# Channel-mix feed-forward, Mamba selective-scan block, second channel-mix feed-forward, pipelined by chunk

A Trainium2 kernel in raw Bass, and a series of changes to it. Each change is traced through the code, then its result is given.

The sequence is cut into chunks of T = 128 positions for two batches at a time, and `run(body, eng)` walks the chunk index `it` on every engine. Each iteration has 32 steps `s`; at fixed steps it mixes the scan of chunk `it`, the preparation of chunk `it + 1` (`front`) and the second feed-forward of chunk `it - 1` (`back`). PE writes into four PSUM banks handed out in the order of `GROUPS`, and `bank_free` returns the wait for the reader of a bank's last contents. In the scan ACT makes `decay` in two slots, POOL fills the four-slot ring `h`, DVE scans it, and ACT saves the last column. `Marks` turns a name and a chunk into a semaphore count: the name's position in its list plus the chunk times the list's length.

## The inputs

The reference program's inputs, by name, type and shape:

~~~text
L0_attn_x: float32 [4, 2048, 512]
L0_attn_ln_w: float32 [512]
L0_attn_ln_b: float32 [512]
L0_attn_W_in: float32 [2048, 512]
L0_attn_W_conv: float32 [1024, 4]
L0_attn_b_conv: float32 [1024]
L0_attn_W_xproj: float32 [64, 1024]
L0_attn_W_dt: float32 [1024, 32]
L0_attn_b_dt: float32 [1024]
L0_attn_A_log: float32 [1024, 16]
L0_attn_D_skip: float32 [1024]
L0_attn_W_out: float32 [512, 1024]
L0_ffn_W_r: float32 [512, 512]
L0_ffn_W_k: float32 [512, 512]
L0_ffn_W_v: float32 [512, 512]
L0_ffn_mu_r: float32 [512]
L0_ffn_mu_k: float32 [512]
~~~

## The kernel

This version passes the check below. Parts that the changes do not touch are left out, as marked.

~~~python
from contextlib import ExitStack
import concourse.bass as bass
from concourse import mybir
ALU = mybir.AluOpType
ACT = mybir.ActivationFunctionType
F32 = mybir.dt.float32
I32 = mybir.dt.int32
P = 128
T = 128
SEG = T + 1
EPS = 1e-5
RSQRT_GUESS = 1597463007.0
NEWTON = 4
class Marks:
    def __init__(self, sem, names):
        self.sem, self.names = sem, names.split() if isinstance(names, str) else names
        assert len(set(self.names)) == len(self.names)
    def at(self, chunk, name):
        return chunk * len(self.names) + (self.names.index(name) + 1)
def due(value):
    return not isinstance(value, int) or value > 0
def build(nc, x, mu_r, mu_k, w_r, w_k, w_v, ln_w, ln_b, w_in, w_conv, b_conv, w_x, w_dt, b_dt,
          a_log, d_skip, w_out, out):
    BATCHES, L, D = x.shape
    E, NS = a_log.shape
    R = w_dt.shape[0]
    KC = w_conv.shape[1]
    B = 2
    PAIRS = BATCHES // B
    NCH = L // T * PAIRS
    W = B * T
    CT, ET = D // P, E // P
    HT = ET // 2
    TB = W // P
    NSTEP = 2 * NS
    XR = R + 2 * NS
    NEXP, NSTT = NSTEP * HT, NSTEP * TB
    RING = 4
    LAG = 2
    SAVE = 3
    BANKS = 4
    NBG = 2
    NG = NSTEP // NBG
    assert TB == 2 and CT == 4 and HT == 4 and T == P and PAIRS == 2 and R == 32 and NS == 16 and XR == 64
    with ExitStack() as ctx:
        def sb(name, shape, dt=F32):
            return ctx.enter_context(nc.sbuf_tensor(name, shape, dt))
        def ps(name, shape):
            return ctx.enter_context(nc.psum_tensor(name, shape, F32))
        def sem(name):
            return ctx.enter_context(nc.semaphore(name))
# ... lines 52 to 71 left out
        stats = [sb(f"stats{i}", [P, TB, 6]) for i in range(3)]
        mv = [sb(f"mv{i}", [P, TB, 2]) for i in range(3)]
        nv = [sb(f"nv{i}", [P, 2 * TB]) for i in range(3)]
        nt = [sb(f"nt{i}", [P, 2 * TB]) for i in range(3)]
        rs = [sb(f"rs{i}", [P, 2 * TB]) for i in range(3)]
        xn_col = sb("xn_col", [P, CT, W])
        xs_pad = sb("xs_pad", [P, 2, 2, B, T + KC - 1])
        xs_last = sb("xs_last", [P, PAIRS, ET, B, KC - 1])
        xc2 = sb("xc2", [P, ET, W])
        th = sb("th", [P, 2, 512])
        zth = sb("zth", [P, 512])
        gate = sb("gate", [P, ET, W])
        xdbl = sb("xdbl", [P, W])
        c_rows = sb("c_rows", [P, PAIRS, TB, NS])
        delta = sb("delta", [P, 2, HT, W])
        u = sb("u", [P, 2, HT, W])
        b_all = sb("b_all", [P, 2, NBG, W])
        decay = sb("decay", [P, 2, HT, B, SEG])
        h = sb("h", [P, RING, HT, B, SEG])
        state = sb("state", [P, PAIRS, NSTEP, HT, B])
        y_rows = sb("y_rows", [P, 2, TB, 512])
        b_dram = nc.dram_tensor("b_scratch", (NCH, NS * W), F32).ap()
# ... lines 94 to 109 left out
        f_dve = [Marks(sem(f"ffn{i}_dve"), "st0 st1 mv0 mv1 ln0 ln1 xk0 xk1 xk2 xk3 "
                       "xr0 xr1 xr2 xr3 g0 g1 o0 o1") for i in range(2)]
        f_pool = [Marks(sem(f"ffn{i}_pool"), ["v"] + newton) for i in range(2)]
        m_pe = Marks(sem("mamba_pe"), "T0 T1 xs0 xs1 xs2 xs3 xp")
        m_act = Marks(sem("mamba_act"), "xn0 xn1 xn2 xn3 raw0 lead0 last0 tapa0 tapb0 "
                      "raw1 lead1 last1 tapa1 tapb1 th0 raw2 lead2 last2 tapa2 tapb2 th1 "
                      "raw3 lead3 last3 tapa3 tapb3 th2 th3 xp")
        taps = [f"c{q}{c}" for q in range(KC - 1) for c in "ab"]
        m_dve = Marks(sem("mamba_dve"), ["st0", "st1", "mv0", "mv1", "ln0", "ln1", "in0", "in1"] + [
            t for do in "t0 t1 s0 s1 t2 t3 s2 s3".split()
            for t in ([q + do[1] for q in taps] if do[0] == "t" else ["silu" + do[1]])])
        m_pool = Marks(sem("mamba_pool"), ["v", "v2"] + newton + ["res"])
        h_pe = Marks(sem("half_pe"), "C dt0_0 dt0_1 sd0_0 sd0_1 dt1_0 dt1_1 sd1_0 sd1_1")
        h_act = Marks(sem("half_act"), ["C"] + [
            f"{q}{hf}" for hf in range(2)
            for q in ("xa", "xb", "xc", "xd", "abs", "exp", "ln", "da", "db", "dc", "dd", "ya", "yb")])
        h_dve = Marks(sem("half_dve"), "delta0 delta1")
        h_pool = Marks(sem("half_pool"), "u0 u1")
        z_pe = Marks(sem("gate_pe"), "0 1 2 3")
        z_act = Marks(sem("gate_act"), "0 1 2 3")
# ... lines 130 to 132 left out
        GROUPS = [("f0T0", 1, f_act[0], "xn0"), ("f0T1", 1, f_act[0], "xn1"),
# ... lines 134 to 138 left out
                  ("dt1_1", 0, h_act, "xd1"), ("f0v1", 1, f_dve[0], "g1"),
                  ("o0", -1, y_dve, "x0"), ("o1", -1, y_dve, "x1"),
                  ("z2", 0, z_dve, "2"), ("z3", 0, z_dve, "3"),
                  ("mT0", 1, m_act, "xn1"), ("mT1", 1, m_act, "xn3"),
                  ("sd1_0", 0, h_act, "ya1"), ("sd1_1", 0, h_act, "yb1"),
                  ("xs0", 1, m_act, "tapb0"), ("xs1", 1, m_act, "tapb1"),
                  ("f1T0", -1, f_act[1], "xn0"), ("f1T1", -1, f_act[1], "xn1"),
                  ("xs2", 1, m_act, "tapb2"), ("xs3", 1, m_act, "tapb3"),
                  ("f1k0", -1, f_act[1], "rel0"), ("f1k1", -1, f_act[1], "rel1"),
                  ("xp", 1, m_act, "xp"), ("f1r0", -1, f_act[1], "th0"), ("C", 1, h_act, "C"),
                  ("dt0_0", 1, h_act, "xb0"), ("dt0_1", 1, h_act, "xd0"),
                  ("f1r1", -1, f_act[1], "th1"),
                  ("f1v0", -1, f_dve[1], "g0"), ("f1v1", -1, f_dve[1], "g1"),
                  ("YT0", 0, y_dve, "g0"), ("YT1", 0, y_dve, "g1"),
                  ("sd0_0", 1, h_act, "ya0"), ("sd0_1", 1, h_act, "yb0")]
        SLOTS = -(-len(GROUPS) // BANKS) * BANKS
        NUMBER = {g[0]: n for n, g in enumerate(GROUPS)}
        def bank(group):
            return mm[:, NUMBER[group] % BANKS, :]
        def bank_free(it, group):
            n = NUMBER[group] - BANKS
            while True:
                if n < 0:
                    n, it = n + SLOTS, it - 1
                if n < len(GROUPS):
                    _, off, marks, name = GROUPS[n]
                    if not isinstance(it, int) or 0 <= it + off < NCH:
                        return marks.sem, marks.at(it + off, name)
                if it < -2:
                    return None
                n -= BANKS
        def soft(hf):
            return u[:, 0, :, :].rearrange("p e w -> p (e w)") if hf == 0 else \
                ffn_row[1][:, :, :].rearrange("p b d -> p (b d)")
        def mix(i, q):
            return ffn_mix[i if q == 1 else 1 - i]
        def col3(t):
            return t.rearrange("p (b t) -> p b t", b=B)
        def fcol(i, ct, lo):
            return ffn_col[i][:, ct, :].rearrange("p (b s) -> p b s", b=B)[:, :, lo:lo + T]
        def run(body, eng):
            for it in (-2, -1, 0, 1):
                body(it, it % PAIRS)
            with eng.Fori(1, NCH // PAIRS - 1) as turn:
                for pair in range(PAIRS):
                    body(turn * PAIRS + pair, pair)
            for it in (NCH - 2, NCH - 1, NCH):
                body(it, it % PAIRS)
        def has(it, off):
            return not isinstance(it, int) or 0 <= it + off < NCH
# ... lines 189 to 191 left out
            def rows_of(dram, k, pair, tb):
                return dram[B * pair + tb, bass.ds((k - pair) * (T // PAIRS), T), :]
# ... lines 194 to 252 left out
        def _(pe):
# ... lines 254 to 266 left out
            def ffn_turn(it, i, k):
                pe.wait_ge(f_dve[i].sem, f_dve[i].at(k, "ln1"))
                turn_rows(it, i, f"f{i}", ffn_row[i], f_pe[i], k, None)
            def ffn_r(it, i, k, tb):
                pe.wait_ge(f_dve[i].sem, f_dve[i].at(k, "xr3"))
                if free := bank_free(it, f"f{i}r{tb}"):
                    pe.wait_ge(*free)
                for ct in range(CT):
                    last = pe.matmul(bank(f"f{i}r{tb}"), mix(i, 0)[:, ct, tb * P:(tb + 1) * P],
                                     wr_sb[:, ct, :], start=ct == 0, stop=ct == CT - 1)
                last.then_inc(f_pe[i].sem, 1)
            def ffn_k(it, i, k, j):
                pe.wait_ge(f_dve[i].sem, f_dve[i].at(k, "xk3"))
                if free := bank_free(it, f"f{i}k{j}"):
                    pe.wait_ge(*free)
                o = bank(f"f{i}k{j}").rearrange("p (c w) -> p c w", c=2)
                for c in range(2):
                    dt = 2 * j + c
                    for ct in range(CT):
                        last = pe.matmul(o[:, c, :], wk_sb[:, ct, dt * P:(dt + 1) * P],
                                         mix(i, 1)[:, ct, :], start=ct == 0, stop=ct == CT - 1)
                last.then_inc(f_pe[i].sem, 1)
            def ffn_v(it, i, k, tb):
                pe.wait_ge(f_act[i].sem, f_act[i].at(k, "sq1"))
                if free := bank_free(it, f"f{i}v{tb}"):
                    pe.wait_ge(*free)
                for ct in range(CT):
                    last = pe.matmul(bank(f"f{i}v{tb}"), ffn_col[i][:, ct, tb * P:(tb + 1) * P],
                                     wv_sb[:, ct, :], start=ct == 0, stop=ct == CT - 1)
                last.then_inc(f_pe[i].sem, 1)
            def mamba_turn(it, k):
                pe.wait_ge(m_dve.sem, m_dve.at(k, "in1"))
                turn_rows(it, 0, "m", ffn_row[0], m_pe, k, None)
            def project(it, group, e0, marks):
                if free := bank_free(it, group):
                    pe.wait_ge(*free)
                o = bank(group).rearrange("p (c w) -> p c w", c=2)
                for c in range(2):
                    for ct in range(CT):
                        last = pe.matmul(o[:, c, :], win_sb[:, ct, e0 + c * P:e0 + (c + 1) * P],
                                         xn_col[:, ct, :], start=ct == 0, stop=ct == CT - 1)
                last.then_inc(marks.sem, 1)
            def xs(it, k, j):
                pe.wait_ge(m_act.sem, m_act.at(k, "xn3"))
                project(it, f"xs{j}", 2 * j * P, m_pe)
            def z(it, j):
                project(it, f"z{j}", E + 2 * j * P, z_pe)
            def xproj(it, k, part):
                pe.wait_ge(m_dve.sem, m_dve.at(k, f"silu{2 * part + 1}"))
                if part == 0:
                    if free := bank_free(it, "xp"):
                        pe.wait_ge(*free)
                for et in range(HT * part, HT * part + HT):
                    last = pe.matmul(bank("xp")[0:XR, 0:W], wx_sb[:, et, :], xc2[:, et, :],
                                     start=et == 0, stop=et == ET - 1)
                if part == 1:
                    last.then_inc(m_pe.sem, 1)
            def turn_c(it, k):
                pe.wait_ge(m_act.sem, m_act.at(k, "xp"))
                if free := bank_free(it, "C"):
                    pe.wait_ge(*free)
                for tb in range(TB):
                    last = pe.transpose(bank("C")[:, tb * P:(tb + 1) * P],
                                        xdbl[:, tb * P:(tb + 1) * P], ident[:, :])
                last.then_inc(h_pe.sem, 1)
            def dt_proj(it, hf, j):
                if free := bank_free(it, f"dt{hf}_{j}"):
                    pe.wait_ge(*free)
                o = bank(f"dt{hf}_{j}").rearrange("p (c w) -> p c w", c=2)
                for c in range(2):
                    et = HT * hf + 2 * j + c
                    last = pe.matmul(o[:, c, :], wdt_sb[:, et * P:(et + 1) * P], xdbl[:, :],
                                     start=True, stop=True)
                last.then_inc(h_pe.sem, 1)
            def turn_skip(it, k, hf, tb):
                pe.wait_ge(h_act.sem, h_act.at(k, f"dd{hf}"))
                if free := bank_free(it, f"sd{hf}_{tb}"):
                    pe.wait_ge(*free)
                for e in range(HT):
                    last = pe.transpose(bank(f"sd{hf}_{tb}")[:, e * P:(e + 1) * P],
                                        ffn_mix[1][:, e, tb * P:(tb + 1) * P], ident[:, :])
                last.then_inc(h_pe.sem, 1)
            def turn_y(it, k, j):
                hf = j // 2
                if due(count := NSTT * k + TB * NS * (hf + 1)):
                    pe.wait_ge(y_added, count)
                if free := bank_free(it, f"YT{j}"):
                    pe.wait_ge(*free)
                o = bank(f"YT{j}").rearrange("p (c w) -> p c w", c=2)
                for c in range(2):
                    e = 2 * (j % 2) + c
                    for tb in range(TB):
                        last = pe.transpose(o[:, c, tb * P:(tb + 1) * P],
                                            y_rows[:, hf, tb, e * P:(e + 1) * P], ident[:, :])
                last.then_inc(y_pe.sem, 1)
            def out_proj(it, k, tb, part):
                if part == 0:
# ... lines 364 to 385 left out
            def body(it, pair):
                scan, front, back = has(it, 0), has(it, 1), has(it, -1)
                f, b = it + 1, it - 1
                for s in range(NSTEP):
# ... lines 390 to 417 left out
                    if front and s in (15, 16):
                        xs(it, f, s - 15)
                    if back and s == 17:
                        ffn_turn(it, 1, b)
                    if front and s in (18, 19):
                        xs(it, f, s - 16)
                    if back and s in (20, 21):
                        ffn_k(it, 1, b, s - 20)
                    if front:
                        if s in (22, 23):
                            xproj(it, f, s - 22)
                    if back and s == 24:
                        ffn_r(it, 1, b, 0)
                    if front and s == 25:
                        turn_c(it, f)
                    if front and s == 26:
                        dt_proj(it, 0, 0)
                        dt_proj(it, 0, 1)
                    if back:
                        if s == 26:
                            ffn_r(it, 1, b, 1)
                        if s in (27, 28):
                            ffn_v(it, 1, b, s - 27)
                    if scan and s == 30:
                        turn_y(it, it, 0)
# ... lines 443 to 448 left out
        def _(act):
# ... lines 450 to 456 left out
            def ffn_columns(i, k, pair):
# ... lines 458 to 461 left out
                for j in range(2):
                    act.wait_ge(f_pe[i].sem, f_pe[i].at(k, f"T{j}"))
                    for_j = ffn_col[i][:, 2 * j:2 * j + 2, :].rearrange("p c (b s) -> p (c b) s", b=B)
                    act.activation(for_j[:, :, 1:SEG],
                                   bank(f"f{i}T{j}").rearrange("p (q t) -> p q t", t=T),
                                   ACT.Copy).then_inc(f_act[i].sem, 1)
                both = ffn_col[i][:, :, :].rearrange("p c (b s) -> p (c b) s", b=B)
                last = ffn_last[i][:, pair, :, :].rearrange("p c b -> p (c b)").unsqueeze(2)
# ... lines 470 to 497 left out
            def ffn_tanh(i, k, tb):
                act.wait_ge(f_pe[i].sem, f_pe[i].at(k, f"r{tb}"))
                act.activation(ffn_row[i][:, tb, :], bank(f"f{i}r{tb}"), ACT.Tanh,
                               scale=0.5).then_inc(f_act[i].sem, 1)
            def ffn_relu2(i, k, j):
                act.wait_ge(f_pe[i].sem, f_pe[i].at(k, f"k{j}"))
                act.wait_ge(f_dve[i].sem, f_dve[i].at(k, "xr3"))
                o = ffn_col[i][:, 2 * j:2 * j + 2, 0:W]
                act.activation(o, bank(f"f{i}k{j}").rearrange("p (c w) -> p c w", c=2),
                               ACT.Relu).then_inc(f_act[i].sem, 1)
                act.wait_ge(f_act[i].sem, f_act[i].at(k, f"rel{j}"))
                act.activation(o, o, ACT.Square).then_inc(f_act[i].sem, 1)
            def mamba_columns(k):
                if due(count := z_pe.at(k - 1, "3")):
                    act.wait_ge(z_pe.sem, count)
                for ct in range(CT):
                    if ct % 2 == 0:
                        act.wait_ge(m_pe.sem, m_pe.at(k, f"T{ct // 2}"))
                    act.activation(xn_col[:, ct, :], bank(f"mT{ct // 2}")[:, (ct % 2) * W:(ct % 2 + 1) * W],
                                   ACT.Identity, scale=vec[:, 4, ct:ct + 1],
                                   bias=vec[:, 5, ct:ct + 1]).then_inc(m_act.sem, 1)
            def conv_start(k, j, pair):
                act.wait_ge(m_pe.sem, m_pe.at(k, f"xs{j}"))
                if j >= 2:
                    act.wait_ge(m_dve.sem, m_dve.at(k, f"c2b{j - 2}"))
                else:
                    if due(count := m_dve.at(k - 1, f"c2b{j + 2}")):
                        act.wait_ge(m_dve.sem, count)
                pad = xs_pad[:, j % 2, :, :, :].rearrange("p c b s -> p (c b) s")
                hist = xs_last[:, pair, 2 * j:2 * j + 2, :, :].rearrange("p c b s -> p (c b) s")
                src = bank(f"xs{j}")
                act.activation(pad[:, :, KC - 1:], src.rearrange("p (q t) -> p q t", t=T),
                               ACT.Copy).then_inc(m_act.sem, 1)
                if due(count := m_act.at(k - 1, f"last{j}")):
                    act.wait_ge(m_act.sem, count)
                act.activation(pad[:, :, 0:KC - 1], hist, ACT.Copy).then_inc(m_act.sem, 1)
                act.wait_ge(m_act.sem, m_act.at(k, f"lead{j}"))
                act.activation(hist, pad[:, :, T:T + KC - 1], ACT.Copy).then_inc(m_act.sem, 1)
                if due(count := h_pool.at(k - 1, "u1")):
                    act.wait_ge(h_pool.sem, count)
                if due(count := h_act.at(k - 1, "dd1")):
                    act.wait_ge(h_act.sem, count)
                for c in range(2):
                    et = 2 * j + c
                    act.activation(xc2[:, et, :], src[:, c * W:(c + 1) * W], ACT.Identity,
                                   scale=conv_sb[:, et, KC - 1:KC],
                                   bias=evec[:, 0, et:et + 1]).then_inc(m_act.sem, 1)
            def conv_tanh(k, j):
                act.wait_ge(m_dve.sem, m_dve.at(k, f"c2b{j}"))
                if due(count := m_dve.at(k, f"silu{j - 2}") if j >= 2 else m_dve.at(k - 1, f"silu{j + 2}")):
                    act.wait_ge(m_dve.sem, count)
                act.activation(th[:, j % 2, :], xc2[:, 2 * j:2 * j + 2, :].rearrange("p c w -> p (c w)"),
                               ACT.Tanh, scale=0.5).then_inc(m_act.sem, 1)
            def x_rows(k):
                act.wait_ge(m_pe.sem, m_pe.at(k, "xp"))
                if due(count := h_pe.at(k - 1, "dt1_1")):
                    act.wait_ge(h_pe.sem, count)
                if due(count := 16 * k):
                    act.wait_ge(b_stored, count)
                act.activation(xdbl[0:XR, :], bank("xp")[0:XR, 0:W], ACT.Copy,
                               scale=xscale[:, 0:1]).then_inc(m_act.sem, 1)
            def keep_c(k, pair):
                act.wait_ge(h_pe.sem, h_pe.at(k, "C"))
                if due(count := NSTT * (k - 1)):
                    act.wait_ge(y_added, count)
                act.activation(c_rows[:, pair, :, :],
                               bank("C").rearrange("p (q c) -> p q c", c=P)[:, 0:TB, R + NS:XR],
                               ACT.Copy).then_inc(h_act.sem, 1)
            def softplus_x(k, hf, j):
                if j == 0:
                    if due(count := NEXP * (k - 1) + NEXP // 2 * (hf + 1)):
                        act.wait_ge(decay_done, count)
                act.wait_ge(h_pe.sem, h_pe.at(k, f"dt{hf}_{j}"))
                for e in (2 * j, 2 * j + 1):
                    act.activation(delta[:, hf, e, :], bank(f"dt{hf}_{j}")[:, (e % 2) * W:(e % 2 + 1) * W],
                                   ACT.Identity,
                                   bias=evec[:, 1, HT * hf + e:HT * hf + e + 1]).then_inc(h_act.sem, 1)
            def softplus_exp(k, hf):
                if hf == 0:
                    if due(count := 2 * NSTEP * (k - 1) + NSTEP):
                        act.wait_ge(dbx_done, count)
                else:
                    if due(count := f_dve[1].at(k - 2, "o1")):
                        act.wait_ge(f_dve[1].sem, count)
                    if due(count := h_dve.at(k - 1, "delta1")):
                        act.wait_ge(h_dve.sem, count)
                act.wait_ge(h_act.sem, h_act.at(k, f"xd{hf}"))
                act.activation(soft(hf), delta[:, hf, :, :].rearrange("p e w -> p (e w)"),
                               ACT.Abs).then_inc(h_act.sem, 1)
                act.wait_ge(h_act.sem, h_act.at(k, f"abs{hf}"))
                act.activation(soft(hf), soft(hf), ACT.Exp, scale=-1.0).then_inc(h_act.sem, 1)
            def softplus_ln(k, hf):
                act.wait_ge(h_act.sem, h_act.at(k, f"exp{hf}"))
                act.activation(soft(hf), soft(hf), ACT.Ln, bias=1.0).then_inc(h_act.sem, 1)
            def skip_columns(k, hf, fronted=True):
                if hf == 0:
                    act.wait_ge(f_pe[0].sem, f_pe[0].at(k, "r1"))
                    if due(count := f_pe[1].at(k - 2, "k1")):
                        act.wait_ge(f_pe[1].sem, count)
                    if due(count := h_pe.at(k - 1, "sd1_1")):
                        act.wait_ge(h_pe.sem, count)
                else:
                    if fronted:
                        act.wait_ge(f_pe[0].sem, f_pe[0].at(k + 1, "r1"))
                    act.wait_ge(h_pe.sem, h_pe.at(k, "sd0_1"))
                for e in range(HT):
                    et = HT * hf + e
                    act.activation(ffn_mix[1][:, e, :], xc2[:, et, :], ACT.Copy,
                                   scale=evec[:, 3, et:et + 1]).then_inc(h_act.sem, 1)
            def skip_rows(k, hf, tb):
                act.wait_ge(h_pe.sem, h_pe.at(k, f"sd{hf}_{tb}"))
                if due(count := y_pe.at(k - 1, f"T{2 * hf + 1}")):
                    act.wait_ge(y_pe.sem, count)
                act.activation(y_rows[:, hf, tb, :], bank(f"sd{hf}_{tb}"), ACT.Copy).then_inc(h_act.sem, 1)
            def gate_tanh(k, j):
                act.wait_ge(z_pe.sem, z_pe.at(k, f"{j}"))
                if due(count := z_dve.at(k, "0") + j - 1):
                    act.wait_ge(z_dve.sem, count)
                act.activation(zth[:, :], bank(f"z{j}"), ACT.Tanh, scale=0.5).then_inc(z_act.sem, 1)
            def decays(it, s):
                hf, n = divmod(s, NS)
                act.wait_ge(h_dve.sem, h_dve.at(it, f"delta{hf}"))
                if due(count := NSTEP * it + s - 1):
                    act.wait_ge(scan_done, count)
                for e in range(HT):
                    act.activation(decay[:, s % 2, e, :, 1:SEG], col3(delta[:, hf, e, :]), ACT.Exp,
                                   scale=neg_a[:, HT * hf + e, n:n + 1]).then_inc(decay_done, 1)
            def save(it, s, pair):
                if due(count := NSTEP * it + s + 1):
                    act.wait_ge(scan_done, count)
                if due(count := 2 * NSTEP * it + 2 * s + 1):
                    act.wait_ge(dbx_done, count)
                act.activation(state[:, pair, s, :, :], h[:, s % RING, :, :, T], ACT.Copy).then_inc(saved, 1)
            def body(it, pair):
# ... lines 632 to 634 left out
                for s in range(NSTEP):
# ... lines 636 to 689 left out
                        if s == 22:
                            conv_start(f, 3, other)
                    if back and s == 22:
                        ffn_before(1, b, 0, scan, front)
                    if front and s in (23, 24):
                        conv_tanh(f, s - 21)
                    if back and s in (23, 24):
                        ffn_relu2(1, b, s - 23)
                    if front:
                        if s == 26:
                            x_rows(f)
                        if s == 27:
                            keep_c(f, other)
                    if back and s == 27:
                        ffn_tanh(1, b, 0)
                    if front:
                        if s == 28:
                            softplus_x(f, 0, 0)
                            softplus_x(f, 0, 1)
                        if s == 29:
                            softplus_exp(f, 0)
                    if back and s == 29:
                        ffn_tanh(1, b, 1)
                    if front:
                        if s == 30:
                            softplus_ln(f, 0)
                        if s == 31:
                            skip_columns(f, 0)
            run(body, act)
        @block.vector
        def _(dve):
            dve.memset(decay[:, :, :, :, :], 0.0).then_inc(init_dve, 1)
            dve.wait_ge(v_loaded, 16 * 9)
            dve.tensor_scalar(vec[:, 2:4, :], vec[:, 0:2, :], -1.0, 1.0, ALU.mult,
                              ALU.add).then_inc(init_dve, 1)
            dve.tensor_scalar(evec[:, 3, :], evec[:, 2, :], 0.5, None, ALU.mult).then_inc(init_dve, 1)
            dve.wait_ge(init_dve, 3)
            def norm_stats(q, marks, k, src):
                for tb in range(TB):
                    dve.bn_stats(stats[q][:, tb, :], src[:, tb, :]).then_inc(marks.sem, 1)
                for tb in range(TB):
                    dve.wait_ge(marks.sem, marks.at(k, f"st{tb}"))
                    dve.sem_inc(passed_dve, 1)
                    dve.bn_aggr(mv[q][:, tb, :], stats[q][:, tb, :]).then_inc(marks.sem, 1)
            def normalise(q, pool_marks, marks, k, src, dst, r0):
                dve.wait_ge(pool_marks.sem, pool_marks.at(k, f"y{NEWTON - 1}"))
                for tb in range(TB):
                    dve.tensor_scalar(dst[:, tb, :], src[:, tb, :], mv[q][:, tb, 0:1],
                                      rs[q][:, r0 + tb:r0 + tb + 1], ALU.subtract,
                                      ALU.mult).then_inc(marks.sem, 1)
            def ffn_stats(i, k, src):
                if due(count := f_pool[i].at(k - 1, "v")):
                    dve.wait_ge(f_pool[i].sem, count)
                norm_stats(i, f_dve[i], k, src)
            def ffn_norm(i, k, src, scanned=True):
                if i == 0:
                    if due(count := m_pe.at(k - 1, "T1")):
                        dve.wait_ge(m_pe.sem, count)
                else:
                    if due(count := f_dve[i].at(k - 1, "o1")):
# ... lines 750 to 752 left out
                normalise(i, f_pool[i], f_dve[i], k, src, ffn_row[i], 0)
            def ffn_mix_in(i, k, q):
                for ct in range(CT):
                    dve.wait_ge(f_act[i].sem, f_act[i].at(k, f"{'pr' if q == 0 else 'pk'}{ct}"))
                    m = col3(mix(i, q)[:, ct, :])
                    dve.scalar_tensor_tensor(out=m, in0=fcol(i, ct, 1), scalar=vec[:, q, ct:ct + 1],
                                             in1=m, op0=ALU.mult, op1=ALU.add).then_inc(f_dve[i].sem, 1)
            def ffn_gate(i, k, tb):
                dve.wait_ge(f_pe[i].sem, f_pe[i].at(k, f"v{tb}"))
                dve.wait_ge(f_act[i].sem, f_act[i].at(k, f"th{tb}"))
                g = ffn_row[i][:, tb, :]
                dve.scalar_tensor_tensor(out=g, in0=g, scalar=1.0, in1=bank(f"f{i}v{tb}"), op0=ALU.add,
                                         op1=ALU.mult).then_inc(f_dve[i].sem, 1)
            def ffn_add(i, k, tb, xx):
                dve.wait_ge(f_dve[i].sem, f_dve[i].at(k, f"g{tb}"))
                dve.scalar_tensor_tensor(out=xx[:, tb, :], in0=ffn_row[i][:, tb, :], scalar=0.25,
                                         in1=xx[:, tb, :], op0=ALU.mult,
                                         op1=ALU.add).then_inc(f_dve[i].sem, 1)
            def mamba_norm(k, pair):
                if due(count := y_dve.at(k - 2, "x1")):
                    dve.wait_ge(y_dve.sem, count)
                normalise(2, m_pool, m_dve, k, xin, res[:, pair, :, :], 0)
                normalise(2, m_pool, m_dve, k, xin, ffn_row[0], TB)
            def conv_taps(k, j):
                for q in range(KC - 1):
                    for c in range(2):
                        et = 2 * j + c
                        if q == 0:
                            dve.wait_ge(m_act.sem, m_act.at(k, f"tap{'ab'[c]}{j}"))
                        else:
                            dve.wait_ge(m_dve.sem, m_dve.at(k, f"c{q - 1}{'ab'[c]}{j}"))
                        o = col3(xc2[:, et, :])
                        dve.scalar_tensor_tensor(out=o, in0=xs_pad[:, j % 2, c, :, q:q + T],
                                                 scalar=conv_sb[:, et, q:q + 1], in1=o, op0=ALU.mult,
                                                 op1=ALU.add).then_inc(m_dve.sem, 1)
            def conv_silu(k, j):
                dve.wait_ge(m_act.sem, m_act.at(k, f"th{j}"))
                o = xc2[:, 2 * j:2 * j + 2, :].rearrange("p c w -> p (c w)")
                dve.scalar_tensor_tensor(out=o, in0=th[:, j % 2, :], scalar=1.0, in1=o, op0=ALU.add,
                                         op1=ALU.mult).then_inc(m_dve.sem, 1)
            def softplus_sum(k, hf):
                dve.wait_ge(h_act.sem, h_act.at(k, f"ln{hf}"))
                d = delta[:, hf, :, :].rearrange("p e w -> p (e w)")
                dve.scalar_tensor_tensor(out=d, in0=d, scalar=0.0,
                                         in1=soft(hf), op0=ALU.max,
                                         op1=ALU.add).then_inc(h_dve.sem, 1)
            def gate_silu(k, j):
                dve.wait_ge(z_act.sem, z_act.at(k, f"{j}"))
                if due(count := y_dve.at(k - 1, f"g{j}")):
                    dve.wait_ge(y_dve.sem, count)
                dve.scalar_tensor_tensor(out=gate[:, 2 * j:2 * j + 2, :].rearrange("p c w -> p (c w)"),
                                         in0=zth[:, :], scalar=1.0, in1=bank(f"z{j}"), op0=ALU.add,
                                         op1=ALU.mult).then_inc(z_dve.sem, 1)
# ... lines 806 to 819 left out
            def out_add(k, tb, pair):
                dve.wait_ge(y_pe.sem, y_pe.at(k, f"o{tb}"))
                dve.wait_ge(m_pool.sem, m_pool.at(k, "res"))
                if due(count := 16 * TB * k):
                    dve.wait_ge(out_stored, count)
                dve.scalar_tensor_tensor(out=xout[:, tb, :], in0=bank(f"o{tb}"), scalar=0.5,
                                         in1=res[:, pair, tb, :], op0=ALU.mult,
                                         op1=ALU.add).then_inc(y_dve.sem, 1)
            def scan(it, s):
                if due(count := 2 * NSTEP * it + 2 * s + 2):
                    dve.wait_ge(dbx_done, count)
# ... lines 831 to 848 left out
            def body(it, pair):
# ... lines 850 to 852 left out
                for s in range(NSTEP):
# ... lines 854 to 897 left out
                        ffn_stats(1, b, xout)
                    if scn and s in (14, 15):
                        gate_silu(it, s - 12)
                    if back and s == 16:
                        ffn_norm(1, b, xout, scn)
                    if front:
                        if s == 17:
                            conv_taps(f, 0)
                        if s == 18:
                            conv_taps(f, 1)
                        if s == 19:
                            conv_silu(f, 0)
                    if back and s == 19:
                        ffn_mix_in(1, b, 1)
                    if back and s == 21:
                        ffn_mix_in(1, b, 0)
                    if front:
                        if s == 20:
                            conv_silu(f, 1)
                            conv_taps(f, 2)
                        if s == 21:
                            conv_taps(f, 3)
                        if s == 22:
                            conv_silu(f, 2)
                        if s == 23:
                            conv_silu(f, 3)
                    if ahead and s == 25:
                        dve.wait_ge(x_loaded, (it + 3) * (16 * TB))
                        ffn_stats(0, it + 2, xin)
                    if front and s == 29:
                        softplus_sum(f, 0)
                    if back:
                        if s == 28:
                            ffn_gate(1, b, 0)
                        if s == 29:
                            ffn_gate(1, b, 1)
                            ffn_add(1, b, 0, xout)
                            ffn_add(1, b, 1, xout)
                    if ahead and s == 30:
# ... lines 937 to 939 left out
        def _(pool):
# ... lines 941 to 958 left out
            def rsqrt(q, marks, k, n):
# ... lines 960 to 962 left out
                pool.tensor_scalar(y.bitcast(I32), v.bitcast(I32), -0.5, RSQRT_GUESS, ALU.mult,
                                   ALU.add).then_inc(marks.sem, 1)
                before = "guess"
                for i in range(NEWTON):
# ... lines 967 to 976 left out
            def ffn_rstd(i, k):
                if due(count := f_dve[i].at(k - 1, "ln1")):
                    pool.wait_ge(f_dve[i].sem, count)
                pool.wait_ge(f_dve[i].sem, f_dve[i].at(k, "mv1"))
                pool.sem_inc(passed_pool, 1)
                pool.tensor_scalar(nv[i][:, 0:TB], mv[i][:, :, 1], 1.0, EPS, ALU.mult,
                                   ALU.add).then_inc(f_pool[i].sem, 1)
                rsqrt(i, f_pool[i], k, TB)
            def mamba_rstd(k):
                if due(count := m_dve.at(k - 1, "in1")):
                    pool.wait_ge(m_dve.sem, count)
                pool.wait_ge(m_dve.sem, m_dve.at(k, "mv1"))
                pool.sem_inc(passed_pool, 1)
                pool.tensor_scalar(nv[2][:, 0:TB], mv[2][:, :, 1], 1.0, EPS, ALU.mult,
                                   ALU.add).then_inc(m_pool.sem, 1)
                pool.tensor_scalar(nv[2][:, TB:2 * TB], mv[2][:, :, 1], 1.0 + EPS, EPS * EPS, ALU.mult,
                                   ALU.add).then_inc(m_pool.sem, 1)
                rsqrt(2, m_pool, k, 2 * TB)
            def make_res(k, pair):
                pool.wait_ge(m_dve.sem, m_dve.at(k, "ln1"))
                pool.tensor_tensor(res[:, pair, :, :], res[:, pair, :, :], xin[:, :, :], ALU.add).then_inc(m_pool.sem, 1)
            def make_u(k, hf):
                pool.wait_ge(h_dve.sem, h_dve.at(k, f"delta{hf}"))
                pool.wait_ge(m_dve.sem, m_dve.at(k, "silu3"))
                if hf == 1:
                    if due(count := y_pe.at(k - 1, "o1")):
                        pool.wait_ge(y_pe.sem, count)
                pool.tensor_tensor(u[:, hf, :, :], delta[:, hf, :, :], xc2[:, HT * hf:HT * (hf + 1), :],
                                   ALU.mult).then_inc(h_pool.sem, 1)
            def products(it, s, pair):
                hf, n = divmod(s, NS)
                if due(count := NSTT * it + TB * (s - RING + 1)):
                    pool.wait_ge(h_turned, count)
                    pool.sem_inc(passed_pool, 1)
                if due(count := NSTEP * it + s - RING + 1):
                    pool.wait_ge(saved, count)
                    pool.sem_inc(passed_pool, 1)
                pool.tensor_copy(h[:, s % RING, :, :, 0], state[:, pair, s, :, :]).then_inc(dbx_done, 1)
                j = s // NBG
                if s % NBG == 0:
                    pool.wait_ge(b_loaded[j % 2], it * (16 * NG // 2) + 16 * (j // 2 + 1))
                if n == 0:
                    pool.wait_ge(h_pool.sem, h_pool.at(it, f"u{hf}"))
                bb = b_all[:, j % 2, s % NBG, :].rearrange("p (b t) -> p b t", b=B)
                pool.tensor_tensor(h[:, s % RING, :, :, 1:SEG],
                                   u[:, hf, :, :].rearrange("p e (b t) -> p e b t", b=B),
                                   bb.unsqueeze(1).broadcast_to([P, HT, B, T]),
                                   ALU.mult).then_inc(dbx_done, 1)
            def body(it, pair):
                scn, front, back, ahead = has(it, 0), has(it, 1), has(it, -1), has(it, 2)
                f, b = it + 1, it - 1
                for s in range(NSTEP):
# ... lines 1029 to 1031 left out
                        mamba_rstd(f)
                    if scn and s == 14:
                        make_u(it, 1)
                    if back and s == 15:
                        ffn_rstd(1, b)
                    if front and s == 18:
                        make_res(f, (pair + 1) % PAIRS)
                    if ahead and s == 27:
                        ffn_rstd(0, it + 2)
                    if front and s == 31:
                        make_u(f, 0)
            run(body, pool)
def kernel(L0_attn_x, L0_attn_ln_w, L0_attn_ln_b, L0_attn_W_in, L0_attn_W_conv, L0_attn_b_conv,
           L0_attn_W_xproj, L0_attn_W_dt, L0_attn_b_dt, L0_attn_A_log, L0_attn_D_skip, L0_attn_W_out,
           L0_ffn_W_r, L0_ffn_W_k, L0_ffn_W_v, L0_ffn_mu_r, L0_ffn_mu_k):
    import numpy as np
    import concourse.bacc as bacc
    from concourse.bass_utils import run_bass_kernel_spmd
    def by_tile(v):
        return np.asarray(v).reshape(-1, P).T
    arrays = {
        "x": L0_attn_x, "mu_r": by_tile(L0_ffn_mu_r), "mu_k": by_tile(L0_ffn_mu_k),
        "w_r": np.asarray(L0_ffn_W_r).T, "w_k": np.asarray(L0_ffn_W_k).T,
        "w_v": np.asarray(L0_ffn_W_v).T, "ln_w": by_tile(L0_attn_ln_w), "ln_b": by_tile(L0_attn_ln_b),
        "w_in": np.asarray(L0_attn_W_in).T, "w_conv": L0_attn_W_conv, "b_conv": by_tile(L0_attn_b_conv),
        "w_x": np.asarray(L0_attn_W_xproj).T, "w_dt": np.asarray(L0_attn_W_dt).T,
        "b_dt": by_tile(L0_attn_b_dt), "a_log": L0_attn_A_log, "d_skip": by_tile(L0_attn_D_skip),
        "w_out": np.asarray(L0_attn_W_out).T,
    }
    arrays = {f"in_{n}": np.ascontiguousarray(a) for n, a in arrays.items()}
    nc = bacc.Bacc("TRN2", target_bir_lowering=False, num_devices=1)
    args = [nc.dram_tensor(n, a.shape, mybir.dt.from_np(a.dtype), kind="ExternalInput").ap()
            for n, a in arrays.items()]
    out = nc.dram_tensor("out_0", tuple(L0_attn_x.shape), F32, kind="ExternalOutput").ap()
    build(nc, *args, out)
    r = run_bass_kernel_spmd(nc, [arrays], core_ids=[0])
    return r.results[0]["out_0"]
~~~

## The check

Each version is built for the chip and then run in the instruction-level simulator with its race detector on. The run must end, and the outputs must be finite and agree with the reference within bounds. A version can fail by a data race (a PSUM bank conflict among them), a semaphore race, a deadlock, NaN or inf, wrong values, a read of memory that it has not written, or a refusal by the build. The simulator fills memory that was never written with NaN and refuses most reads of bytes that still belong to an earlier tile.

## Change 1, to the kernel above

~~~diff
--- before.py
+++ after.py
@@ -924,7 +924,7 @@
                     if ahead and s == 25:
                         dve.wait_ge(x_loaded, (it + 3) * (16 * TB))
                         ffn_stats(0, it + 2, xin)
-                    if front and s == 29:
+                    if front and s == 27:
                         softplus_sum(f, 0)
                     if back:
                         if s == 28:
@@ -1014,7 +1014,7 @@
                 pool.tensor_copy(h[:, s % RING, :, :, 0], state[:, pair, s, :, :]).then_inc(dbx_done, 1)
                 j = s // NBG
                 if s % NBG == 0:
-                    pool.wait_ge(b_loaded[j % 2], it * (16 * NG // 2) + 16 * (j // 2 + 1))
+                    pool.wait_ge(b_loaded[j % 2], it * (16 * 4) + 16 * (j // 2 + 1))
                 if n == 0:
                     pool.wait_ge(h_pool.sem, h_pool.at(it, f"u{hf}"))
                 bb = b_all[:, j % 2, s % NBG, :].rearrange("p (b t) -> p b t", b=B)
@@ -1038,7 +1038,7 @@
                         make_res(f, (pair + 1) % PAIRS)
                     if ahead and s == 27:
                         ffn_rstd(0, it + 2)
-                    if front and s == 31:
+                    if front and s == 29:
                         make_u(f, 0)
             run(body, pool)
 def kernel(L0_attn_x, L0_attn_ln_w, L0_attn_ln_b, L0_attn_W_in, L0_attn_W_conv, L0_attn_b_conv,
~~~

The change moves `softplus_sum(f, 0)` from step 29 to 27 and `make_u(f, 0)` from step 31 to 29, and writes the per-iteration term of the `b_loaded` wait in `products` as `16 * 4`. Two things are to be checked: whether ACT can reach `softplus_ln(f, 0)` at step 30 while DVE waits at step 27, and whether the `b_loaded` count covers the load of the `b_all` slot being read.

`softplus_sum(f, 0)` waits for `h_act.at(k, "ln0")`. `h_act` has 27 names and `ln0` is the eighth, so at `it` = 0, with f = 1, the count is 35. `softplus_exp` at step 29 brings the semaphore to 34; the 35th increment belongs to `softplus_ln(f, 0)`, in the closing lines of ACT's step 30. Ahead of them in that step stands `decays(0, 30)`, which refills slot 0 of `decay` and waits for `NSTEP * it + s - 1` = 29 on `scan_done`. At one count per scan, 29 is `scan(0, 28)`. DVE issues that scan at step 28, behind `softplus_sum` at step 27. DVE waits for ACT's `Ln`, ACT waits for DVE's scan, and neither moves.

In `products`, `NG` is 16, so slot `j % 2` takes eight loads of 16 per iteration, 128 counts; `it * (16 * 4)` advances by 64. At `it` = 1, j = 0 asks for 80, which chunk 0's loads already passed, so the load is not covered. At `it` = 0 the term is zero, so the deadlock is met first.

Verdict: it deadlocks.

Result: the version deadlocked.

~~~text
DeadlockException: Deadlock detected!
simulate(): machine quiescent with 10 timeline(s) still parked — deadlock:
  Core 0: DVE waits for ACT, ACT waits for DVE.
  The program has branches, so an instruction said to be still to come may never run.
  Core 0: DVE is stuck at I-9326 (TensorScalarPtr, kernel.py:796): half_act (Sem132) is 34 and must be >= 35. ACT I-5741 (Activation, kernel.py:591) would add 1, but comes 7 instructions after I-5733, where ACT is stuck; 127 more instructions would add to it.
  Core 0: ACT is stuck at I-5733 (Activation, kernel.py:623): scan_done (Sem115) is 28 and must be >= 29. DVE I-9329 (TensorScalarPtr, kernel.py:834) would add 1, but comes 2 instructions after I-9326, where DVE is stuck; 163 more instructions would add to it.
[cut]
~~~

## Change 2, to the kernel above

~~~diff
--- before.py
+++ after.py
@@ -116,8 +116,7 @@
                       "raw3 lead3 last3 tapa3 tapb3 th2 th3 xp")
         taps = [f"c{q}{c}" for q in range(KC - 1) for c in "ab"]
         m_dve = Marks(sem("mamba_dve"), ["st0", "st1", "mv0", "mv1", "ln0", "ln1", "in0", "in1"] + [
-            t for do in "t0 t1 s0 s1 t2 t3 s2 s3".split()
-            for t in ([q + do[1] for q in taps] if do[0] == "t" else ["silu" + do[1]])])
+            t for j in range(4) for t in [f"{q}{j}" for q in taps] + [f"silu{j}"]])
         m_pool = Marks(sem("mamba_pool"), ["v", "v2"] + newton + ["res"])
         h_pe = Marks(sem("half_pe"), "C dt0_0 dt0_1 sd0_0 sd0_1 dt1_0 dt1_1 sd1_0 sd1_1")
         h_act = Marks(sem("half_act"), ["C"] + [
@@ -145,7 +144,7 @@
                   ("f1T0", -1, f_act[1], "xn0"), ("f1T1", -1, f_act[1], "xn1"),
                   ("xs2", 1, m_act, "tapb2"), ("xs3", 1, m_act, "tapb3"),
                   ("f1k0", -1, f_act[1], "rel0"), ("f1k1", -1, f_act[1], "rel1"),
-                  ("xp", 1, m_act, "xp"), ("f1r0", -1, f_act[1], "th0"), ("C", 1, h_act, "C"),
+                  ("xp", 1, m_act, "xp"), ("C", 1, h_act, "C"), ("f1r0", -1, f_act[1], "th0"),
                   ("dt0_0", 1, h_act, "xb0"), ("dt0_1", 1, h_act, "xd0"),
                   ("f1r1", -1, f_act[1], "th1"),
                   ("f1v0", -1, f_dve[1], "g0"), ("f1v1", -1, f_dve[1], "g1"),
~~~

The change lists the `m_dve` marks as taps then silu for each `j`, and places `C` before `f1r0` in `GROUPS`, with the instruction order of every engine unchanged. Two things are to be checked: whether every `m_dve` count waited on is reachable and covers its producer in DVE's issue order, and whether `bank_free` still protects each bank when PE issues `f1r0` before `C`.

DVE issues taps 0, taps 1, `silu0`, `silu1`, taps 2, taps 3, `silu2`, `silu3`, six taps each. After eight norm marks these are increments 9 to 36. The new names put `c2b1` at 21, which is `silu0`'s increment, and `c2b3` at 35, which is `silu2`'s. `silu0` needs `th0` and `silu2` needs `th2`; `m_act` lists them ahead of `th1` and `th3`, so both counts arrive and cover the taps. Inside taps 1 and 3 each `m_dve` wait rises by one, to an increment already issued: `c1a1` waits for 16, given by `c0b1`. `silu0` is now named 15, but `conv_tanh(k, 2)` also waits for `c2b2` at 28, past 21. `silu2` is now named 29, but `conv_tanh(k + 1, 0)`, which waits for it, also waits for its own chunk's `c2b0`, past `silu2`'s increment 35. `silu1` and `silu3` stay at 22 and 36.

With `xp` as entry n, `C` is n + 1 and `f1r0` is n + 2. One bank holds `xs3`, `C`, `f1r1`, issued at PE's steps 19, 25, 26. Another holds `f1k0`, `f1r0`, `f1v0`, at 20, 24, 27. Within each bank the table follows the issue order, so `bank_free` names the true predecessor. `f1r0` at step 24 now waits for `rel0`, which ACT gives at step 23 from `f1k0` of PE's step 20 and `xr3` of DVE's step 21.

Verdict: it passes the check.

Result: the version passed the check.

## Change 3, on top of change 2

~~~diff
--- before.py
+++ after.py
@@ -78,7 +78,7 @@
         xs_pad = sb("xs_pad", [P, 2, 2, B, T + KC - 1])
         xs_last = sb("xs_last", [P, PAIRS, ET, B, KC - 1])
         xc2 = sb("xc2", [P, ET, W])
-        th = sb("th", [P, 2, 512])
+        th = sb("th", [P, 512])
         zth = sb("zth", [P, 512])
         gate = sb("gate", [P, ET, W])
         xdbl = sb("xdbl", [P, W])
@@ -310,16 +310,14 @@
                 project(it, f"xs{j}", 2 * j * P, m_pe)
             def z(it, j):
                 project(it, f"z{j}", E + 2 * j * P, z_pe)
-            def xproj(it, k, part):
-                pe.wait_ge(m_dve.sem, m_dve.at(k, f"silu{2 * part + 1}"))
-                if part == 0:
-                    if free := bank_free(it, "xp"):
-                        pe.wait_ge(*free)
-                for et in range(HT * part, HT * part + HT):
+            def xproj(it, k):
+                pe.wait_ge(m_dve.sem, m_dve.at(k, "silu3"))
+                if free := bank_free(it, "xp"):
+                    pe.wait_ge(*free)
+                for et in range(ET):
                     last = pe.matmul(bank("xp")[0:XR, 0:W], wx_sb[:, et, :], xc2[:, et, :],
                                      start=et == 0, stop=et == ET - 1)
-                if part == 1:
-                    last.then_inc(m_pe.sem, 1)
+                last.then_inc(m_pe.sem, 1)
             def turn_c(it, k):
                 pe.wait_ge(m_act.sem, m_act.at(k, "xp"))
                 if free := bank_free(it, "C"):
@@ -423,13 +421,13 @@
                     if back and s in (20, 21):
                         ffn_k(it, 1, b, s - 20)
                     if front:
-                        if s in (22, 23):
-                            xproj(it, f, s - 22)
+                        if s == 23:
+                            xproj(it, f)
+                        if s == 24:
+                            turn_c(it, f)
                     if back and s == 24:
                         ffn_r(it, 1, b, 0)
                     if front and s == 25:
-                        turn_c(it, f)
-                    if front and s == 26:
                         dt_proj(it, 0, 0)
                         dt_proj(it, 0, 1)
                     if back:
@@ -543,9 +541,9 @@
                                    bias=evec[:, 0, et:et + 1]).then_inc(m_act.sem, 1)
             def conv_tanh(k, j):
                 act.wait_ge(m_dve.sem, m_dve.at(k, f"c2b{j}"))
-                if due(count := m_dve.at(k, f"silu{j - 2}") if j >= 2 else m_dve.at(k - 1, f"silu{j + 2}")):
-                    act.wait_ge(m_dve.sem, count)
-                act.activation(th[:, j % 2, :], xc2[:, 2 * j:2 * j + 2, :].rearrange("p c w -> p (c w)"),
+                if j >= 1:
+                    act.wait_ge(m_dve.sem, m_dve.at(k, f"silu{j - 1}"))
+                act.activation(th[:, :], xc2[:, 2 * j:2 * j + 2, :].rearrange("p c w -> p (c w)"),
                                ACT.Tanh, scale=0.5).then_inc(m_act.sem, 1)
             def x_rows(k):
                 act.wait_ge(m_pe.sem, m_pe.at(k, "xp"))
@@ -695,25 +693,23 @@
                     if back and s in (23, 24):
                         ffn_relu2(1, b, s - 23)
                     if front:
+                        if s == 25:
+                            x_rows(f)
                         if s == 26:
-                            x_rows(f)
-                        if s == 27:
                             keep_c(f, other)
+                            softplus_x(f, 0, 0)
                     if back and s == 27:
                         ffn_tanh(1, b, 0)
                     if front:
+                        if s == 27:
+                            softplus_x(f, 0, 1)
+                            softplus_exp(f, 0)
                         if s == 28:
-                            softplus_x(f, 0, 0)
-                            softplus_x(f, 0, 1)
-                        if s == 29:
-                            softplus_exp(f, 0)
-                    if back and s == 29:
+                            softplus_ln(f, 0)
+                    if back and s == 28:
                         ffn_tanh(1, b, 1)
-                    if front:
-                        if s == 30:
-                            softplus_ln(f, 0)
-                        if s == 31:
-                            skip_columns(f, 0)
+                    if front and s == 30:
+                        skip_columns(f, 0)
             run(body, act)
         @block.vector
         def _(dve):
@@ -787,7 +783,7 @@
             def conv_silu(k, j):
                 dve.wait_ge(m_act.sem, m_act.at(k, f"th{j}"))
                 o = xc2[:, 2 * j:2 * j + 2, :].rearrange("p c w -> p (c w)")
-                dve.scalar_tensor_tensor(out=o, in0=th[:, j % 2, :], scalar=1.0, in1=o, op0=ALU.add,
+                dve.scalar_tensor_tensor(out=o, in0=th[:, :], scalar=1.0, in1=o, op0=ALU.add,
                                          op1=ALU.mult).then_inc(m_dve.sem, 1)
             def softplus_sum(k, hf):
                 dve.wait_ge(h_act.sem, h_act.at(k, f"ln{hf}"))
@@ -903,27 +899,26 @@
                         if s == 17:
                             conv_taps(f, 0)
                         if s == 18:
+                            conv_silu(f, 0)
                             conv_taps(f, 1)
                         if s == 19:
-                            conv_silu(f, 0)
+                            conv_silu(f, 1)
                     if back and s == 19:
                         ffn_mix_in(1, b, 1)
-                    if back and s == 21:
-                        ffn_mix_in(1, b, 0)
                     if front:
                         if s == 20:
-                            conv_silu(f, 1)
                             conv_taps(f, 2)
                         if s == 21:
+                            conv_silu(f, 2)
                             conv_taps(f, 3)
                         if s == 22:
-                            conv_silu(f, 2)
-                        if s == 23:
                             conv_silu(f, 3)
+                    if back and s == 22:
+                        ffn_mix_in(1, b, 0)
                     if ahead and s == 25:
                         dve.wait_ge(x_loaded, (it + 3) * (16 * TB))
                         ffn_stats(0, it + 2, xin)
-                    if front and s == 29:
+                    if front and s == 27:
                         softplus_sum(f, 0)
                     if back:
                         if s == 28:
@@ -1037,7 +1032,7 @@
                         make_res(f, (pair + 1) % PAIRS)
                     if ahead and s == 27:
                         ffn_rstd(0, it + 2)
-                    if front and s == 31:
+                    if front and s == 29:
                         make_u(f, 0)
             run(body, pool)
 def kernel(L0_attn_x, L0_attn_ln_w, L0_attn_ln_b, L0_attn_W_in, L0_attn_W_conv, L0_attn_b_conv,
~~~

The change reduces `th` to one buffer, merges `xproj` into one call, and reschedules the conv, softplus and `ffn_mix_in(1, b, 0)` steps. Two things are to be checked: whether `conv_tanh` overwrites `th` only after the previous `conv_silu` has read it, and whether the waits among `conv_silu(f, 3)`, `ffn_mix_in(1, b, 0)`, `ffn_relu2` and `conv_tanh(f, 3)` form no cycle.

DVE issues taps 0, `silu0`, taps 1, `silu1`, taps 2, `silu2`, taps 3, `silu3`, the order of the `m_dve` names. `conv_tanh(k, j)` waits for `silu{j - 1}` when j >= 1. For j = 0 its wait on `c2b0`, count 36k + 14, lies past `silu3` of chunk k - 1 at 36k. The single `th` is read before each rewrite.

At `it` = 1 both `front` and `back` hold, with f = 2 and b = 0. DVE's step 22 runs `conv_silu(f, 3)` and, behind it, `ffn_mix_in(1, b, 0)`. The first waits for `th3`, count 2 * 29 + 28 = 86 on `m_act`, which `conv_tanh(f, 3)` gives at ACT's step 24. In step 23 ACT has `conv_tanh(f, 2)`, which gives 85, and then `ffn_relu2(1, b, 0)`, which waits for `xr3`, count 14 on `f_dve[1]`. `ffn_mix_in(1, b, 1)` left that semaphore at 10; the four `xr` increments come from `ffn_mix_in(1, b, 0)`, which DVE reaches only after `conv_silu(f, 3)`. DVE waits for ACT's step 24, and ACT in step 23 waits for DVE.

Verdict: it deadlocks.

Result: the version deadlocked.

~~~text
DeadlockException: Deadlock detected!
simulate(): machine quiescent with 12 timeline(s) still parked — deadlock:
  Core 0: DVE waits for ACT, ACT waits for DVE.
  The program has branches, so an instruction said to be still to come may never run.
  Core 0: DVE is stuck at I-9709 (TensorScalarPtr, kernel.py:786): mamba_act (Sem128) is 85 and must be >= 86. ACT I-6137 (Activation, kernel.py:546) would add 1, but comes 10 instructions after I-6123, where ACT is stuck; 88 more instructions would add to it.
  Core 0: ACT is stuck at I-6123 (Activation, kernel.py:503): ffn1_dve (Sem124) is 10 and must be >= 14. DVE I-9711 (TensorScalarPtr, kernel.py:753) would add 1, but comes 1 instruction after I-9709, where DVE is stuck; 97 more instructions would add to it.
[cut]
~~~

## Change 4, on top of change 2

~~~diff
--- before.py
+++ after.py
@@ -78,7 +78,7 @@
         xs_pad = sb("xs_pad", [P, 2, 2, B, T + KC - 1])
         xs_last = sb("xs_last", [P, PAIRS, ET, B, KC - 1])
         xc2 = sb("xc2", [P, ET, W])
-        th = sb("th", [P, 2, 512])
+        th = sb("th", [P, 512])
         zth = sb("zth", [P, 512])
         gate = sb("gate", [P, ET, W])
         xdbl = sb("xdbl", [P, W])
@@ -310,16 +310,14 @@
                 project(it, f"xs{j}", 2 * j * P, m_pe)
             def z(it, j):
                 project(it, f"z{j}", E + 2 * j * P, z_pe)
-            def xproj(it, k, part):
-                pe.wait_ge(m_dve.sem, m_dve.at(k, f"silu{2 * part + 1}"))
-                if part == 0:
-                    if free := bank_free(it, "xp"):
-                        pe.wait_ge(*free)
-                for et in range(HT * part, HT * part + HT):
+            def xproj(it, k):
+                pe.wait_ge(m_dve.sem, m_dve.at(k, "silu3"))
+                if free := bank_free(it, "xp"):
+                    pe.wait_ge(*free)
+                for et in range(ET):
                     last = pe.matmul(bank("xp")[0:XR, 0:W], wx_sb[:, et, :], xc2[:, et, :],
                                      start=et == 0, stop=et == ET - 1)
-                if part == 1:
-                    last.then_inc(m_pe.sem, 1)
+                last.then_inc(m_pe.sem, 1)
             def turn_c(it, k):
                 pe.wait_ge(m_act.sem, m_act.at(k, "xp"))
                 if free := bank_free(it, "C"):
@@ -423,13 +421,13 @@
                     if back and s in (20, 21):
                         ffn_k(it, 1, b, s - 20)
                     if front:
-                        if s in (22, 23):
-                            xproj(it, f, s - 22)
+                        if s == 23:
+                            xproj(it, f)
+                        if s == 24:
+                            turn_c(it, f)
                     if back and s == 24:
                         ffn_r(it, 1, b, 0)
                     if front and s == 25:
-                        turn_c(it, f)
-                    if front and s == 26:
                         dt_proj(it, 0, 0)
                         dt_proj(it, 0, 1)
                     if back:
@@ -543,9 +541,9 @@
                                    bias=evec[:, 0, et:et + 1]).then_inc(m_act.sem, 1)
             def conv_tanh(k, j):
                 act.wait_ge(m_dve.sem, m_dve.at(k, f"c2b{j}"))
-                if due(count := m_dve.at(k, f"silu{j - 2}") if j >= 2 else m_dve.at(k - 1, f"silu{j + 2}")):
-                    act.wait_ge(m_dve.sem, count)
-                act.activation(th[:, j % 2, :], xc2[:, 2 * j:2 * j + 2, :].rearrange("p c w -> p (c w)"),
+                if j >= 1:
+                    act.wait_ge(m_dve.sem, m_dve.at(k, f"silu{j - 1}"))
+                act.activation(th[:, :], xc2[:, 2 * j:2 * j + 2, :].rearrange("p c w -> p (c w)"),
                                ACT.Tanh, scale=0.5).then_inc(m_act.sem, 1)
             def x_rows(k):
                 act.wait_ge(m_pe.sem, m_pe.at(k, "xp"))
@@ -695,25 +693,23 @@
                     if back and s in (23, 24):
                         ffn_relu2(1, b, s - 23)
                     if front:
+                        if s == 25:
+                            x_rows(f)
                         if s == 26:
-                            x_rows(f)
-                        if s == 27:
                             keep_c(f, other)
+                            softplus_x(f, 0, 0)
                     if back and s == 27:
                         ffn_tanh(1, b, 0)
                     if front:
+                        if s == 27:
+                            softplus_x(f, 0, 1)
+                            softplus_exp(f, 0)
                         if s == 28:
-                            softplus_x(f, 0, 0)
-                            softplus_x(f, 0, 1)
-                        if s == 29:
-                            softplus_exp(f, 0)
-                    if back and s == 29:
+                            softplus_ln(f, 0)
+                    if back and s == 28:
                         ffn_tanh(1, b, 1)
-                    if front:
-                        if s == 30:
-                            softplus_ln(f, 0)
-                        if s == 31:
-                            skip_columns(f, 0)
+                    if front and s == 30:
+                        skip_columns(f, 0)
             run(body, act)
         @block.vector
         def _(dve):
@@ -787,7 +783,7 @@
             def conv_silu(k, j):
                 dve.wait_ge(m_act.sem, m_act.at(k, f"th{j}"))
                 o = xc2[:, 2 * j:2 * j + 2, :].rearrange("p c w -> p (c w)")
-                dve.scalar_tensor_tensor(out=o, in0=th[:, j % 2, :], scalar=1.0, in1=o, op0=ALU.add,
+                dve.scalar_tensor_tensor(out=o, in0=th[:, :], scalar=1.0, in1=o, op0=ALU.add,
                                          op1=ALU.mult).then_inc(m_dve.sem, 1)
             def softplus_sum(k, hf):
                 dve.wait_ge(h_act.sem, h_act.at(k, f"ln{hf}"))
@@ -903,27 +899,28 @@
                         if s == 17:
                             conv_taps(f, 0)
                         if s == 18:
+                            conv_silu(f, 0)
                             conv_taps(f, 1)
                         if s == 19:
-                            conv_silu(f, 0)
+                            conv_silu(f, 1)
                     if back and s == 19:
                         ffn_mix_in(1, b, 1)
                     if back and s == 21:
                         ffn_mix_in(1, b, 0)
                     if front:
                         if s == 20:
-                            conv_silu(f, 1)
                             conv_taps(f, 2)
                         if s == 21:
+                            conv_silu(f, 2)
                             conv_taps(f, 3)
                         if s == 22:
-                            conv_silu(f, 2)
-                        if s == 23:
                             conv_silu(f, 3)
+                    if back and s == 22:
+                        ffn_mix_in(1, b, 0)
                     if ahead and s == 25:
                         dve.wait_ge(x_loaded, (it + 3) * (16 * TB))
                         ffn_stats(0, it + 2, xin)
-                    if front and s == 29:
+                    if front and s == 27:
                         softplus_sum(f, 0)
                     if back:
                         if s == 28:
@@ -1037,7 +1034,7 @@
                         make_res(f, (pair + 1) % PAIRS)
                     if ahead and s == 27:
                         ffn_rstd(0, it + 2)
-                    if front and s == 31:
+                    if front and s == 29:
                         make_u(f, 0)
             run(body, pool)
 def kernel(L0_attn_x, L0_attn_ln_w, L0_attn_ln_b, L0_attn_W_in, L0_attn_W_conv, L0_attn_b_conv,
~~~

The change reduces `th` to one buffer, merges `xproj`, moves the conv and softplus steps earlier, and adds an `ffn_mix_in(1, b, 0)` call at step 22 beside the one at step 21. Two things are to be checked: whether `conv_tanh` writes `th` only after the previous `conv_silu` has read it, and whether `ffn_mix[0]` contents and `f_dve[1]` increments per chunk match what their consumers expect.

DVE's taps and silus now alternate as the `m_dve` names do. `conv_tanh` waits for `silu{j - 1}`, and for j = 0 `c2b0` at 36k + 14 lies past the earlier chunk's `silu3` at 36k. The single `th` is safe.

`f_dve[1]` has `xr0` to `xr3` at 11 to 14. The `ffn_mix_in(1, b, 0)` of step 21 gives these; the one of step 22 adds four increments that no name stands for and a second sum into `ffn_mix[0]`. `ffn_relu2` waits for 14, so step 21 alone lets ACT overwrite `ffn_col[1]`, which the second call still reads.

At `it` = 1 DVE leaves `conv_silu(f, 3)` on `th3`, which ACT gives at step 24 just before `ffn_relu2(1, b, 1)`. ACT's `Relu` then writes `ffn_col[1][:, 2:4, 0:W]` while the second call reads `fcol(i, ct, 1)` for ct = 2, waiting only on `pr2`, met earlier. Nothing orders the two: a race on `ffn_col[1]`. It precedes the other faults: ct = 0 and 1 are ordered by `th3`, though they read squared data, and `ffn_r` follows `turn_c`, which waits for ACT's step 25.

Verdict: it fails with a data race.

Result: the version failed with a data race.

~~~text
RaceCondition: Single-core race (core 0)
READ(ffn_col1) without proper synchronization with prior op WRITE(ffn_col1) which is Activation instruction #501, but this READ is only synchronized with Activation instructions through #500.
Prior Instruction I-6140 : ACT Activation wait:S[ffn1_dve]>=14 out=[dt.float32@ffn_col1_set+516:[[1032, 128], [258, 2], [1, 256]]] in=[dt.float32@mm_set+512:[[2048, 128], [1, 512]], 0, 1, 0] func=ActivationFunctionType.Relu  update:S[ffn1_act]++1
[cut]
~~~

## Change 5, on top of change 2

~~~diff
--- before.py
+++ after.py
@@ -78,7 +78,7 @@
         xs_pad = sb("xs_pad", [P, 2, 2, B, T + KC - 1])
         xs_last = sb("xs_last", [P, PAIRS, ET, B, KC - 1])
         xc2 = sb("xc2", [P, ET, W])
-        th = sb("th", [P, 2, 512])
+        th = sb("th", [P, 512])
         zth = sb("zth", [P, 512])
         gate = sb("gate", [P, ET, W])
         xdbl = sb("xdbl", [P, W])
@@ -310,16 +310,14 @@
                 project(it, f"xs{j}", 2 * j * P, m_pe)
             def z(it, j):
                 project(it, f"z{j}", E + 2 * j * P, z_pe)
-            def xproj(it, k, part):
-                pe.wait_ge(m_dve.sem, m_dve.at(k, f"silu{2 * part + 1}"))
-                if part == 0:
-                    if free := bank_free(it, "xp"):
-                        pe.wait_ge(*free)
-                for et in range(HT * part, HT * part + HT):
+            def xproj(it, k):
+                pe.wait_ge(m_dve.sem, m_dve.at(k, "silu3"))
+                if free := bank_free(it, "xp"):
+                    pe.wait_ge(*free)
+                for et in range(ET):
                     last = pe.matmul(bank("xp")[0:XR, 0:W], wx_sb[:, et, :], xc2[:, et, :],
                                      start=et == 0, stop=et == ET - 1)
-                if part == 1:
-                    last.then_inc(m_pe.sem, 1)
+                last.then_inc(m_pe.sem, 1)
             def turn_c(it, k):
                 pe.wait_ge(m_act.sem, m_act.at(k, "xp"))
                 if free := bank_free(it, "C"):
@@ -423,13 +421,13 @@
                     if back and s in (20, 21):
                         ffn_k(it, 1, b, s - 20)
                     if front:
-                        if s in (22, 23):
-                            xproj(it, f, s - 22)
+                        if s == 23:
+                            xproj(it, f)
+                        if s == 24:
+                            turn_c(it, f)
                     if back and s == 24:
                         ffn_r(it, 1, b, 0)
                     if front and s == 25:
-                        turn_c(it, f)
-                    if front and s == 26:
                         dt_proj(it, 0, 0)
                         dt_proj(it, 0, 1)
                     if back:
@@ -543,9 +541,9 @@
                                    bias=evec[:, 0, et:et + 1]).then_inc(m_act.sem, 1)
             def conv_tanh(k, j):
                 act.wait_ge(m_dve.sem, m_dve.at(k, f"c2b{j}"))
-                if due(count := m_dve.at(k, f"silu{j - 2}") if j >= 2 else m_dve.at(k - 1, f"silu{j + 2}")):
-                    act.wait_ge(m_dve.sem, count)
-                act.activation(th[:, j % 2, :], xc2[:, 2 * j:2 * j + 2, :].rearrange("p c w -> p (c w)"),
+                if j >= 1:
+                    act.wait_ge(m_dve.sem, m_dve.at(k, f"silu{j - 1}"))
+                act.activation(th[:, :], xc2[:, 2 * j:2 * j + 2, :].rearrange("p c w -> p (c w)"),
                                ACT.Tanh, scale=0.5).then_inc(m_act.sem, 1)
             def x_rows(k):
                 act.wait_ge(m_pe.sem, m_pe.at(k, "xp"))
@@ -695,25 +693,23 @@
                     if back and s in (23, 24):
                         ffn_relu2(1, b, s - 23)
                     if front:
+                        if s == 25:
+                            x_rows(f)
                         if s == 26:
-                            x_rows(f)
-                        if s == 27:
                             keep_c(f, other)
+                            softplus_x(f, 0, 0)
                     if back and s == 27:
                         ffn_tanh(1, b, 0)
                     if front:
+                        if s == 27:
+                            softplus_x(f, 0, 1)
+                            softplus_exp(f, 0)
                         if s == 28:
-                            softplus_x(f, 0, 0)
-                            softplus_x(f, 0, 1)
-                        if s == 29:
-                            softplus_exp(f, 0)
-                    if back and s == 29:
+                            softplus_ln(f, 0)
+                    if back and s == 28:
                         ffn_tanh(1, b, 1)
-                    if front:
-                        if s == 30:
-                            softplus_ln(f, 0)
-                        if s == 31:
-                            skip_columns(f, 0)
+                    if front and s == 30:
+                        skip_columns(f, 0)
             run(body, act)
         @block.vector
         def _(dve):
@@ -787,7 +783,7 @@
             def conv_silu(k, j):
                 dve.wait_ge(m_act.sem, m_act.at(k, f"th{j}"))
                 o = xc2[:, 2 * j:2 * j + 2, :].rearrange("p c w -> p (c w)")
-                dve.scalar_tensor_tensor(out=o, in0=th[:, j % 2, :], scalar=1.0, in1=o, op0=ALU.add,
+                dve.scalar_tensor_tensor(out=o, in0=th[:, :], scalar=1.0, in1=o, op0=ALU.add,
                                          op1=ALU.mult).then_inc(m_dve.sem, 1)
             def softplus_sum(k, hf):
                 dve.wait_ge(h_act.sem, h_act.at(k, f"ln{hf}"))
@@ -923,7 +919,7 @@
                     if ahead and s == 25:
                         dve.wait_ge(x_loaded, (it + 3) * (16 * TB))
                         ffn_stats(0, it + 2, xin)
-                    if front and s == 29:
+                    if front and s == 27:
                         softplus_sum(f, 0)
                     if back:
                         if s == 28:
@@ -1037,7 +1033,7 @@
                         make_res(f, (pair + 1) % PAIRS)
                     if ahead and s == 27:
                         ffn_rstd(0, it + 2)
-                    if front and s == 31:
+                    if front and s == 29:
                         make_u(f, 0)
             run(body, pool)
 def kernel(L0_attn_x, L0_attn_ln_w, L0_attn_ln_b, L0_attn_W_in, L0_attn_W_conv, L0_attn_b_conv,
~~~

The change reduces `th` to one buffer, merges `xproj` into one call, and moves the projection, softplus and `make_u` steps earlier, leaving DVE's conv order as it was. Two things are to be checked: whether the `m_dve` counts in `conv_tanh` hold each `th` write until the previous `conv_silu` has finished, and whether ACT can reach `softplus_ln(f, 0)` while DVE waits in `softplus_sum` at step 27.

DVE issues taps 0, taps 1, `silu0`, `silu1`, taps 2, taps 3, `silu2`, `silu3`, so the silus are increments 21, 22, 35 and 36 of a chunk. The names put `c2b0` to `c2b3` at 14, 21, 28 and 35. The PSUM page of the Trainium skill gives VectorE a strict FIFO queue. `conv_tanh` for j = 0 waits past `silu3` of the chunk before; j = 1 waits for 21, `silu0` itself; j = 2 for 28, past `silu1`; j = 3 for 35, `silu2` itself. `silu0` and `silu2` need `th0` and `th2`, earlier on ACT, so each write of `th` follows the last read without a circle.

`softplus_sum` at step 27 needs `ln0` from ACT's step 28. `decays(it, 28)` waits for 32 * it + 27, scans 0 to 26, all before DVE's step 27. `x_rows`, `keep_c`, `softplus_x` and `ffn_tanh(1, b, 0)` need PE's steps 23 to 25, where `xproj` needs `silu3` of DVE's step 23. `softplus_exp` needs `dbx_done` at 64 * it + 32, POOL's products through step 15. ACT therefore reaches `Ln` while DVE waits, and `make_u` follows on `delta0`.

Verdict: it passes the check.

Result: the version passed the check.
